# A change to a kernel

A Trainium2 kernel in raw Bass. Each change is traced through the code before it is run; then its result is given, and at the end why.

## The inputs

The reference program's inputs, by name, type and shape:

~~~text
x: float32 [32, 32, 256]
cond_2048: float32 [32, 256]
L0_cond_W_ih: float32 [256, 768]
L0_cond_W_hh: float32 [256, 768]
L0_cond_b_ih: float32 [768]
L0_cond_b_hh: float32 [768]
L0_attn_Wq: float32 [2048, 256]
L0_attn_Wk: float32 [2048, 256]
L0_attn_Wv: float32 [2048, 256]
L0_attn_Wo: float32 [256, 2048]
L0_attn_bo: float32 [256]
L0_cond2_b: float32 [256]
L0_ffn_router_w: float32 [8, 256]
L0_ffn_w1: float32 [8, 256, 128]
L0_ffn_w2: float32 [8, 256, 128]
L0_ffn_w3: float32 [8, 128, 256]
~~~

## The kernel

This version passes the check below. Parts that the changes do not touch are left out, as marked.

~~~python
from contextlib import ExitStack
import concourse.bass as bass
from concourse import mybir
F32 = mybir.dt.float32
F16 = mybir.dt.float16
U32 = mybir.dt.uint32
ALU = mybir.AluOpType
ACT = mybir.ActivationFunctionType
AX = mybir.AxisListType
P = 128
BATCH, STEPS, DIM = 32, 32, 256
TOKENS = BATCH * STEPS
KC = DIM // P
HEADS, HEAD_DIM = 32, 64
HALF = HEAD_DIM // 2
PER_GROUP = P // HALF
GROUPS = HEADS // PER_GROUP
CB = 4
CW = DIM // CB
TILE_B = P // STEPS
TILES = TOKENS // P
BH = BATCH // 2
TH = TOKENS // 2
TILES_H = TILES // 2
HP = PER_GROUP // 2
VW = PER_GROUP * HEAD_DIM
EXPERTS, FF = 8, 128
CH_GROUPS = DIM // CB
QUARTERS = 4
QB = BATCH // QUARTERS
QT = TOKENS // QUARTERS
QTILES = QT // P
TOTAL = QUARTERS * EXPERTS
HALF_FIRST = ((0, 0), (0, 1), (1, 0), (1, 1))
CHANNELS_FIRST = ((0, 0), (1, 0), (0, 1), (1, 1))
Y_PIECES = ((0, 0, BH), (0, BH, BATCH), (1, 0, QB), (1, QB, BH), (1, BH, BATCH))
Y_FIRST = 3
X2_LAST = 4 * (GROUPS - 1)
SPLIT = 256.0
STATE_SCALE = -2.0
QK_COLS = KC * 2 * DIM
V_COLS = KC * VW
WO_COLS = HP * DIM
W1_COLS = EXPERTS * KC * FF
W3_COLS = EXPERTS * DIM
RW_COLS = KC * EXPERTS
QK_AT = 0
QK1_AT = QK_AT + QK_COLS
V_AT = QK1_AT + QK_COLS
WO_AT = V_AT + V_COLS
WO_LAST_AT = QK1_AT
RW_AT = WO_AT + WO_COLS
# ... lines 53 to 55 left out
USED_COLS = W3_AT + W3_COLS
A_LOOPS = STEPS // 2
A_SPLIT, A_SPLIT_2, A_SPLIT_END = 3, 9, A_LOOPS - 2
SPLITS = A_SPLIT_END - A_SPLIT
SPLIT_STEP = -(-USED_COLS // SPLITS)
SPLIT_COLS = SPLIT_STEP * SPLITS
X_FIRST = 4
R, N, Z = range(3)
WARM = 20
KEEP_C = 4
ROT = 6
TAB_MASK = ROT * STEPS
TAB_IDENT = TAB_MASK + STEPS
TAB_IOTA = TAB_IDENT + P
TAB_COLS = TAB_IOTA + EXPERTS
def block_kernel(nc: bass.Bass, x_t, h0, w_ih, w_hh, gate_bias, w_first, w_qk, w_v, w_o, bo, tables, w_conv, conv_b, out):
    ctx = ExitStack()
    with ctx:
        def sb(name, shape, dt=F32):
            return ctx.enter_context(nc.sbuf_tensor(name, shape, dt))
        def pb(name, shape):
            return ctx.enter_context(nc.psum_tensor(name, shape, F32))
        def sem(name):
            return ctx.enter_context(nc.semaphore(name))
        ps_s = pb("ps_s", [P, 2, 512])
        ps_qk = pb("ps_qk", [P, 4, 512])
        ps_o = pb("ps_o", [P, 2, 512])
# ... lines 83 to 105 left out
        raw_o = sb("raw_o", [P, WO_COLS])
        tab = sb("tab", [P, TAB_COLS])
        bo_s = sb("bo_s", [P, KC])
        conv_bs = sb("conv_bs", [P, KC])
        k_bd = sb("k_bd", [P, 2, BATCH, PER_GROUP, STEPS])
        v_s = sb("v_s", [P, TILES, VW])
        soft = sb("soft", [P, 2, TILES_H * PER_GROUP, STEPS])
        stats = sb("stats", [P, 2, 3, TILES_H * PER_GROUP])
        turned = sb("turned", [P, 2, TILES_H * PER_GROUP, STEPS])
        p_bd = sb("p_bd", [P, 2, TILES_H * PER_GROUP, P])
        o_hi = sb("o_hi", [P, HP, TOKENS], F16)
        o_lo = sb("o_lo", [P, HP, TOKENS], F16)
        qk_cols = 2 * TOKENS
        q_s = arena[:, 0:qk_cols].rearrange("p (a b t) -> p a b t", a=2, b=BATCH)
        k_s = arena[:, qk_cols:2 * qk_cols].rearrange("p (a b t) -> p a b t", a=2, b=BATCH)
        prods = arena[:, 2 * qk_cols:4 * qk_cols].rearrange("p (u n c) -> p u n c", u=2, n=2)
        gru_room = turned[:, :, :, :].rearrange("p a r t -> p (a r t)")
        keptT, freshT = (gru_room[:, n * CW:(n + 1) * CW] for n in range(2))
        whh_half = soft[:, :, :, :].rearrange("p a r t -> p a (r t)")[:, :, 0:KC * CB * CW]
        def by_batch(a):
            return a.rearrange("p (k b) -> p k b", k=KC)
# ... lines 127 to 135 left out
        at = 3 * qk_cols
# ... lines 137 to 152 left out
        iota = tab[:, TAB_IOTA:TAB_IOTA + EXPERTS]
        def qk_w(w, at, pair, k):
            a = at + (k * 2 + pair) * DIM
            return w[:, a:a + DIM]
        def v_w(w, k):
            return w[:, V_AT + k * VW:V_AT + (k + 1) * VW]
        gate_r = ps_s[:, 0, 0:CW]
        bias_n = bias16[:, :].rearrange("p (a n c) -> p a n c", a=2, n=2)[:, :, 0, :]
        def bank_z(u):
            return ps_s[:, 1, :] if u == 0 else ps_qk[:, 3, :]
        def update(u):
            return bank_z(u)[:, CW:2 * CW]
        def gate_n(u):
            return ps_o[:, u, 0:2 * CW].rearrange("p (a c) -> p a c", a=2)
        def scores(half):
            return ps_s[:, half, :].rearrange("p (r t) -> p r t", t=STEPS)
        def sums(e):
            return ps_o[:, e % 4, :] if e % 4 < 2 else ps_qk[:, e % 4, :]
        def last_sums(q):
            return ps_qk[:, 3 - 2 * q, 0:DIM]
        def attended_in(g, half):
            return ps_s if isinstance(g, int) and (g, half) == (GROUPS - 1, 1) else ps_o
        def over(table, n):
            return table.rearrange("p (o t) -> p o t", o=1).broadcast_to([P, n, STEPS])
        h0_loaded = sem("h0_loaded")
        x_first_loaded = sem("x_first_loaded")
        wih_loaded = sem("wih_loaded")
        whh_loaded = [sem(f"whh_loaded{part}") for part in range(2)]
        none_kept = sem("none_kept")
        bias_loaded = sem("bias_loaded")
        x_loaded = sem("x_loaded")
        first_loaded = [sem(f"first_loaded{part}") for part in range(2)]
        consts_loaded = sem("consts_loaded")
        qk_loaded = sem("qk_loaded")
        v_loaded = sem("v_loaded")
        o_loaded = sem("o_loaded")
        warm_ready = sem("warm_ready")
        ones_ready = sem("ones_ready")
        bias_headed = sem("bias_headed")
        bias_ready = sem("bias_ready")
        k_diag_zeroed = sem("k_diag_zeroed")
        pool_set = sem("pool_set")
        x_ready = sem("x_ready")
        x_projected = sem("x_projected")
        reset_gates = sem("reset_gates")
        cand_gates = sem("cand_gates")
        update_gates = sem("update_gates")
        reset_ready = sem("reset_ready")
        update_ready = sem("update_ready")
        reset_done = sem("reset_done")
        cand_summed = sem("cand_summed")
# ... lines 204 to 227 left out
        scored = sem("scored")
        masked = sem("masked")
        max_ready = sem("max_ready")
        shifted = sem("shifted")
        exp_ready = sem("exp_ready")
        sum_ready = sem("sum_ready")
        rsum_ready = sem("rsum_ready")
        prob_ready = sem("prob_ready")
        prob_turned = sem("prob_turned")
        prob_spread = sem("prob_spread")
        attended = sem("attended")
        o_headed = sem("o_headed")
        o_split = sem("o_split")
        o_projected = sem("o_projected")
        conv_loaded = sem("conv_loaded")
        conv_w_headed = sem("conv_w_headed")
        conv_w_split = sem("conv_w_split")
        conv_bd_dve = sem("conv_bd_dve")
        conv_bd_pool = sem("conv_bd_pool")
# ... lines 247 to 275 left out
        def _(sp):
            sp.dma_start(bias_raw[:, :], gate_bias).then_inc(bias_loaded, 16)
            sp.dma_start(wih, w_ih).then_inc(wih_loaded, 16)
            sp.dma_start(whh[:, R], w_hh[:, R]).then_inc(whh_loaded[0], 16)
            sp.dma_start(whh[:, N:Z + 1], w_hh[:, N:Z + 1]).then_inc(whh_loaded[1], 16)
            sp.dma_start(xT[:, :, X_FIRST:STEPS, :], x_t[:, :, X_FIRST:STEPS, :]).then_inc(x_loaded, 16)
            sp.wait_ge(update_gates, 2)
            for part in range(2):
                cut = (A_SPLIT_2 - A_SPLIT) * SPLIT_STEP
                cols = slice(cut) if part == 0 else slice(cut, SPLIT_COLS)
                sp.dma_start(arena[:, cols], w_first[:, cols]).then_inc(first_loaded[part], 16)
            sp.dma_start(tab[:, :], tables).then_inc(consts_loaded, 16)
            sp.dma_start(conv_bs[:, :], conv_b).then_inc(consts_loaded, 16)
            sp.dma_start(bo_s[:, :], bo).then_inc(consts_loaded, 16)
            def load(raw, w, at, loaded):
                sp.dma_start(raw[:, :], w[bass.ds(at, 1)].rearrange("o p c -> p (o c)")).then_inc(loaded, 16)
            load(raw_qk, w_qk, 0, qk_loaded)
            load(raw_v, w_v, 0, v_loaded)
            load(raw_o, w_o, 0, o_loaded)
            sp.wait_ge(update_gates, STEPS)
            sp.dma_start(conv_raw, w_conv).then_inc(conv_loaded, 16)
            with sp.Fori(1, GROUPS - 2) as j:
                sp.wait_ge(qk_w_ready, j)
                load(raw_qk, w_qk, j, qk_loaded)
                sp.wait_ge(v_w_ready, j)
                load(raw_v, w_v, j, v_loaded)
                sp.wait_ge(o_w_ready, j + 1)
                load(raw_o, w_o, j, o_loaded)
            sp.wait_ge(v_w_ready, GROUPS - 2)
            load(raw_v, w_v, GROUPS - 2, v_loaded)
            sp.wait_ge(o_w_ready, GROUPS - 1)
            load(raw_o, w_o, GROUPS - 2, o_loaded)
            with sp.Fori(0, QUARTERS - 1) as n:
                sp.wait_ge(combined, n * EXPERTS + EXPERTS)
                sp.dma_start(out[bass.ds(n, 1)].rearrange("o q p c -> p (o q) c"), out_f[:, bass.ds(n * QTILES, QTILES), :])\
                    .then_inc(stored, 16)
            for q in range(QTILES):
                sp.wait_ge(tile_done, q + 1)
                sp.dma_start(out[QUARTERS - 1, q], out_f[:, (QUARTERS - 1) * QTILES + q, :]).then_inc(stored, 16)
            sp.wait_ge(stored, 16 * (QUARTERS - 1 + QTILES))
        @block.tensor
        def _(pe):
            def three(ps, a_hi, a_lo, b_hi, b_lo, first, last):
                pe.matmul(ps, a_lo, b_hi, start=first, stop=False)
                pe.matmul(ps, a_hi, b_lo, start=False, stop=False)
                return pe.matmul(ps, a_hi, b_hi, start=False, stop=last)
            def add_input(bank, cols, gate, u):
                for k in range(KC):
                    for c in range(CB):
                        mm = pe.matmul(bank[BATCH * c:BATCH * (c + 1), cols], x_now[:, u, k, :], wih[:, gate, k, c, :],
                                       start=False, stop=False, skip_group_check=True)
                return mm
            def add_state(bank, cols, rows, w, ks=range(KC), last=True):
                for k in ks:
                    for c in range(CB):
                        mm = pe.matmul(bank[BATCH * c:BATCH * (c + 1), cols], rows[:, k, :], w[:, k, c, :],
                                       start=False, stop=last and k == KC - 1, skip_group_check=True)
                return mm
            def gru_inputs(t, u):
                pe.wait_ge(reset_ready, t + 1)
                pe.matmul(gate_r, ones16[:, :], bias16[:, CW:2 * CW], start=True, stop=False, skip_group_check=True)
                pe.matmul(bank_z(u)[:, 0:CW], ones16[:, :], bias16[:, 3 * CW:4 * CW], start=True, stop=False, skip_group_check=True)
                pe.matmul(gate_n(u), ones16[:, :], bias_n, start=True, stop=False, skip_group_check=True)
                pe.wait_ge(x_ready, t + 1)
                add_input(ps_s[:, 0, :], slice(0, CW), R, u)
                add_input(bank_z(u), slice(0, CW), Z, u)
                add_input(ps_o[:, u, :], slice(0, CW), N, u).then_inc(x_projected, 1)
            def gru_state(t, u):
                half = whh_half.rearrange("p n (k c g) -> p n k c g", k=KC, c=CB)
                pe.wait_ge(kept_turned, t + 1)
                add_state(ps_s[:, 0, :], slice(0, CW), by_batch(keptT), half[:, 0], last=False)
                add_state(ps_o[:, u, :], slice(CW, 2 * CW), by_batch(keptT), half[:, 1], ks=range(1), last=False)
                pe.wait_ge(fresh_turned, t + 1)
                add_state(ps_s[:, 0, :], slice(0, CW), by_batch(freshT), whh[:, R]).then_inc(reset_gates, 1)
                add_state(ps_o[:, u, :], slice(CW, 2 * CW), by_batch(keptT), half[:, 1], ks=range(1, KC), last=False)
                add_state(ps_o[:, u, :], slice(CW, 2 * CW), by_batch(freshT), whh[:, N]).then_inc(cand_gates, 1)
                pe.wait_ge(state_ready, t + 1)
                add_state(bank_z(u), slice(0, CW), stateT[:, 1 - u], whh[:, Z]).then_inc(update_gates, 1)
            def project_part(pair, part, steps):
                cols = slice(part * P, part * P + P)
                for k in range(KC):
                    mm = three(ps_qk[:, 2 * pair + part, :].rearrange("p (b t) -> p b t", b=BH)[:, :, steps],
                               qk_w(w_hi, QK_AT, pair, k)[:, cols], qk_w(w_lo, QK_AT, pair, k)[:, cols],
                               hs_hi[:, k, 0:BH, steps], hs_lo[:, k, 0:BH, steps], k == 0, k == KC - 1)
                return mm
            def keep_clock(products, bank):
                for n in range(products):
                    pe.matmul(bank, warm[:, 0:P], warm[:, :], start=True, stop=True)
# ... lines 364 to 378 left out
            for part in range(2):
                mm = project_part(0, part, slice(STEPS - 2, STEPS))
            mm.then_inc(qk_projected, 1)
            pe.wait_ge(fresh_ready, STEPS + 1)
            for part in range(2):
                mm = project_part(1, part, slice(0, STEPS))
            mm.then_inc(qk_projected, 1)
            def project_qk(j, half, pairs=range(2)):
                at = QK1_AT if isinstance(j, int) and j == 1 else QK_AT
                for pair in pairs:
                    if half == 1 or (isinstance(j, int) and j == 1):
                        pe.wait_ge(qk_products, j * 4 + (2 * half + pair - 1))
                    for part in range(2):
                        for k in range(KC):
                            cols = slice(part * P, part * P + P)
                            mm = three(ps_qk[:, 2 * pair + part, :],
                                       qk_w(w_hi, at, pair, k)[:, cols], qk_w(w_lo, at, pair, k)[:, cols],
                                       hs_hi[:, k, half * BH:(half + 1) * BH, :], hs_lo[:, k, half * BH:(half + 1) * BH, :],
                                       k == 0, k == KC - 1)
                    mm.then_inc(qk_projected, 1)
            def project_v(j, pairs=range(TILES // 2)):
                for n in pairs:
                    if n >= 2:
                        pe.wait_ge(v_ready, j * 4 + (n - 1))
                    elif not (isinstance(j, int) and j == 0):
                        pe.wait_ge(o_split, j * 4 + (n - 1))
                    for h in range(2):
                        tile = 2 * n + h
                        seqs = slice(tile * TILE_B, (tile + 1) * TILE_B)
                        for k in range(KC):
                            mm = three(ps_o[:, n % 2, h * VW:(h + 1) * VW],
                                       hs_hi[:, k, seqs, :], hs_lo[:, k, seqs, :],
                                       v_w(w_hi, k), v_w(w_lo, k), k == 0, k == KC - 1)
                    mm.then_inc(v_projected, 1)
            def score(g, half):
                pe.wait_ge(k_spread, g * 2 + (half + 1))
                pe.wait_ge(qk_rotated, g * 4 + (2 * half + 2))
                for tile in range(TILES_H):
                    for part in range(2):
                        for b in range(TILE_B):
                            seq = half * BH + tile * TILE_B + b
                            mm = pe.matmul(ps_s[STEPS * b:STEPS * (b + 1), half, tile * P:(tile + 1) * P],
                                           q_s[:, part, seq, :], k_bd[:, part, seq, :, :],
                                           start=(part == 0), stop=(part == 1), skip_group_check=True)
                mm.then_inc(scored, 1)
            def attend(g, half):
                pe.wait_ge(prob_spread, g * 2 + (half + 1))
                if half == 0:
                    pe.wait_ge(v_ready, g * 4 + 4)
                for hp in range(HP):
                    if half == 1 and attended_in(g, half) is ps_o:
                        pe.wait_ge(o_split, g * 4 + (hp + 1))
                    for tile in range(TILES_H):
                        for e in range(2):
                            head = 2 * hp + e
                            mm = pe.matmul(attended_in(g, half)[HEAD_DIM * e:HEAD_DIM * (e + 1), hp, tile * P:(tile + 1) * P],
                                           v_s[:, half * TILES_H + tile, head * HEAD_DIM:(head + 1) * HEAD_DIM],
                                           p_bd[:, half, tile * PER_GROUP + head, :], start=True, stop=True,
                                           skip_group_check=True)
                    mm.then_inc(attended, 1)
            def project_o(g, order):
                pe.wait_ge(o_w_ready, g + 1)
                into, more = isinstance(g, int) and g == GROUPS - 1, isinstance(g, int) and g == GROUPS - 2
                for half, m in order:
                    if m == 0:
                        pe.wait_ge(o_split, g * 4 + (2 * half + 2))
                    for hp in range(HP):
                        at = (WO_LAST_AT if into else WO_AT) + hp * DIM + m * P
                        mm = three(ps_qk[:, 2 * m + half, :], w_hi[:, at:at + P], w_lo[:, at:at + P],
                                   o_hi[:, hp, half * TH:(half + 1) * TH], o_lo[:, hp, half * TH:(half + 1) * TH],
                                   hp == 0 and not into, hp == HP - 1 and not more)
                    mm.then_inc(o_projected, 1)
            def group(g):
                attend(g, 0)
                score(g + 1, 0)
                attend(g, 1)
                pe.wait_ge(qk_products, g * 4 + 8)
                project_o(g, HALF_FIRST)
                score(g + 1, 1)
                pe.wait_ge(qk_w_ready, g + 1)
                pe.wait_ge(x2_updated, g * 4 + 8)
                project_qk(g + 2, 0)
                pe.wait_ge(v_w_ready, g + 1)
                project_v(g + 1)
                project_qk(g + 2, 1)
# ... lines 464 to 489 left out
            def turn_residual(m, tiles):
                for tile in tiles:
                    a, b = divmod(tile % TILES_H * DIM + m * P, 512)
                    mm = pe.matmul((ps_s, ps_o)[tile // TILES_H][:, a, b:b + P], x2[:, m, tile * TILE_B:(tile + 1) * TILE_B, :],
                                   ident, start=True, stop=True)
                return mm
            def convolve(m):
                pe.wait_ge(x_split, 2 * (m + 1))
                for d in range(STEPS):
                    w = conv_bd[:, m * STEPS + d].rearrange("p c t n -> p (c t) n")
                    cols = slice(d * BATCH, (d + 1) * BATCH)
                    a, b = divmod(d * BATCH, 512)
                    mm = three(ps_qk[:, 2 * m + a, b:b + BATCH], w[:, :, 0], w[:, :, 1],
                               xc_hi[:, m, cols], xc_lo[:, m, cols], True, True)
                mm.then_inc(convolved, 1)
            def expand(n, e):
                for i, at in enumerate((W1_AT, W2_AT)):
                    for k in range(KC):
                        a = at + (e * KC + k) * FF
                        mm = three(ps_s[:, e % 2, i * QT:(i + 1) * QT], w_hi[:, a:a + FF], w_lo[:, a:a + FF],
                                   y_hi[:, k, bass.ds(n * QT, QT)], y_lo[:, k, bass.ds(n * QT, QT)], k == 0, k == KC - 1)
                mm.then_inc(expanded, 1)
            def contract(e):
                a = W3_AT + e * DIM
                for q in range(QTILES):
                    mm = three(sums(e)[:, q * DIM:(q + 1) * DIM],
                               hid_hi[:, e % 2, q * P:(q + 1) * P], hid_lo[:, e % 2, q * P:(q + 1) * P],
                               w_hi[:, a:a + DIM], w_lo[:, a:a + DIM], True, True)
                mm.then_inc(contracted, 1)
            def contract_last():
                a = W3_AT + (EXPERTS - 1) * DIM
                for q in range(QTILES):
                    three(last_sums(q), hid_hi[:, 1, q * P:(q + 1) * P], hid_lo[:, 1, q * P:(q + 1) * P],
                          w_hi[:, a:a + DIM], w_lo[:, a:a + DIM], True, True).then_inc(contracted, 1)
# ... lines 524 to 535 left out
            def route_tokens():
                pe.wait_ge(y_split, len(Y_PIECES))
                for tile in range(TILES):
                    for k in range(KC):
                        a = RW_AT + k * EXPERTS
                        mm = three(ps_qk[:, 0, tile * EXPERTS:(tile + 1) * EXPERTS],
                                   y_hi[:, k, tile * P:(tile + 1) * P], y_lo[:, k, tile * P:(tile + 1) * P],
                                   w_hi[:, a:a + EXPERTS], w_lo[:, a:a + EXPERTS], k == 0, k == KC - 1)
                mm.then_inc(routed, 1)
# ... lines 545 to 571 left out
        def _(act):
# ... lines 573 to 586 left out
            for n, (part, gate) in enumerate(((0, R), (1, N))):
                act.wait_ge(whh_loaded[part], 16)
                last = nc.scalar.activation(whh_half[:, n], whh[:, gate].rearrange("p k c g -> p (k c g)"), ACT.Copy, scale=0.5)
            last.then_inc(kept_turned, 1)
            act.wait_ge(hs_saved, 2)
            def gru_steps(i, split):
                for u in range(2):
# ... lines 594 to 603 left out
                    if split and u == 0:
                        cols = bass.ds((i - A_SPLIT) * SPLIT_STEP, SPLIT_STEP)
                        nc.scalar.activation(w_hi[:, cols], arena[:, cols], ACT.Copy, scale=SPLIT).then_inc(w_headed, 1)
                if split:
                    nc.scalar.activation(arena[:, cols], arena[:, cols], ACT.Copy, scale=SPLIT).then_inc(w_scaled, 1)
            gru_steps(0, False)
            act.wait_ge(x_loaded, 16)
# ... lines 611 to 620 left out
            act.wait_ge(state_ready, STEPS + 1)
            nc.scalar.copy(hs_hi[:, :, :, STEPS - 1], stateT[:, 1, :, :]).then_inc(last_headed, 1)
            act.wait_ge(consts_loaded, 48)
            for m in range(KC):
                nc.scalar.activation(x2[:, m, :, :], xT[:, m, 0:STEPS, :].rearrange("p t b -> p b t"), ACT.Identity,
                                     bias=bo_s[:, m:m + 1]).then_inc(x2_updated, 2)
            def spread_k(j, half, heads):
                act.wait_ge(qk_rotated, j * 4 + (2 * half + 1))
                for h in heads:
                    rows = slice(HALF * h, HALF * (h + 1))
                    last = nc.scalar.copy(k_bd[rows, :, half * BH:(half + 1) * BH, h, :],
                                          k_s[rows, :, half * BH:(half + 1) * BH, :])
                if h == PER_GROUP - 1:
                    last.then_inc(k_spread, 1)
            def exponent(g, half):
                act.wait_ge(shifted, g * 2 + (half + 1))
                nc.scalar.activation(scores(half), soft[:, half, :, :], ACT.Exp).then_inc(exp_ready, 1)
            def head_o(g, n):
                act.wait_ge(attended, g * 4 + (n + 1))
                half, hp = n // 2, n % 2
                nc.scalar.copy(o_hi[:, hp, half * TH:(half + 1) * TH], attended_in(g, half)[:, hp, :]).then_inc(o_headed, 1)
            def take_v(j, pairs=range(TILES // 2)):
                for n in pairs:
                    act.wait_ge(v_projected, j * 4 + (n + 1))
                    nc.scalar.copy(v_s[:, 2 * n:2 * n + 2, :], ps_o[:, n % 2, :]).then_inc(v_ready, 1)
            def spread_p(g, half, blocks=range(TILE_B)):
                act.wait_ge(prob_turned, g * 2 + (half + 1))
                for b in blocks:
                    part = slice(STEPS * b, STEPS * (b + 1))
                    last = nc.scalar.copy(p_bd[part, half, :, STEPS * b:STEPS * (b + 1)], turned[part, half, :, :])
                if b == TILE_B - 1:
                    last.then_inc(prob_spread, 1)
            early, late = range(PER_GROUP // 2), range(PER_GROUP // 2, PER_GROUP)
            def group(g):
                spread_k(g + 1, 1, early)
                head_o(g, 2)
                head_o(g, 3)
                exponent(g + 1, 0)
                spread_k(g + 1, 1, late)
                spread_p(g + 1, 0)
                exponent(g + 1, 1)
                for n in range(TILES // 2):
                    take_v(g + 1, range(n, n + 1))
                    spread_p(g + 1, 1, range(n, n + 1))
                spread_k(g + 2, 0, range(PER_GROUP))
                head_o(g + 1, 0)
                head_o(g + 1, 1)
            def last_groups(g):
                spread_k(g + 1, 1, early)
                spread_k(g + 1, 1, late)
                head_o(g, 2)
                head_o(g, 3)
                exponent(g + 1, 0)
                spread_p(g + 1, 0, range(1))
                take_v(g + 1, range(1))
                spread_p(g + 1, 0, range(1, 2))
                take_v(g + 1, range(1, 2))
                exponent(g + 1, 1)
                spread_p(g + 1, 0, range(2, TILE_B))
                take_v(g + 1, range(2, 4))
                spread_p(g + 1, 1)
                for n in range(4):
                    head_o(g + 1, n)
            act.wait_ge(k_diag_zeroed, 2)
            spread_k(0, 0, range(PER_GROUP))
            spread_k(0, 1, range(PER_GROUP))
            exponent(0, 0)
            spread_k(1, 0, early)
            take_v(0, range(2))
            act.wait_ge(pool_set, 1)
            spread_p(0, 0, range(TILE_B // 2))
            take_v(0, range(2, 3))
            exponent(0, 1)
            take_v(0, range(3, 4))
            spread_p(0, 0, range(TILE_B // 2, TILE_B))
            spread_k(1, 0, late)
            spread_p(0, 1)
            head_o(0, 0)
            head_o(0, 1)
            with act.Fori(0, GROUPS - 2) as g:
                group(g)
            last_groups(GROUPS - 2)
            nc.scalar.preload_act_table(ACT.Silu)
            def xc(part, m, half):
                return part[:, m, :].rearrange("p (c b) -> p c b", b=BATCH)[:, :, half * BH:(half + 1) * BH]
            for m in range(KC):
                for half in range(2):
                    act.wait_ge(x_turned, 2 * m + half + 1)
                    nc.scalar.copy(xc(xc_hi, m, half), x_turned_f[:, m, :, half * BH:(half + 1) * BH]).then_inc(x_headed, 1)
            def head_y(n):
                m, a, b = Y_PIECES[n]
                act.wait_ge(y_turned, n + 1)
                nc.scalar.activation(y_hi[:, m, a * STEPS:b * STEPS], y_turned_f[:, m, a:b, :].rearrange("p b t -> p (b t)"),
                                     ACT.Identity, bias=conv_bs[:, m:m + 1]).then_inc(y_headed, 1)
            def take_residual(half):
                act.wait_ge(residual_turned, half + 1)
                bank = (ps_s, ps_o)[half]
                nc.scalar.copy(out_f[:, half * TILES_H:(half + 1) * TILES_H, :].rearrange("p n c -> p (n c)"),
                               bank[:, :, :].rearrange("p a c -> p (a c)")).then_inc(residual_ready, 1)
            take_residual(0)
            for n in range(len(Y_PIECES)):
                head_y(n)
            def silu(n, e, first):
                act.wait_ge(expanded, n * EXPERTS + (e + 1))
                if not (first and e < 2):
                    act.wait_ge(hidden_ready, n * EXPERTS + (e - 1))
                nc.scalar.activation(gate_f[:, e % 2, :], ps_s[:, e % 2, 0:QT], ACT.Silu, scale=1.0 / SPLIT)\
                    .then_inc(silu_ready, 1)
            def head_hidden(n, e, first):
                act.wait_ge(hidden_ready, n * EXPERTS + (e + 1))
                if not (first and e < 2):
                    act.wait_ge(contracted, n * EXPERTS + (e - 1))
                nc.scalar.copy(hid_hi[:, e % 2, :], hid_f[:, e % 2, :]).then_inc(hidden_headed, 1)
            def quarter(n, first=False):
                for e in range(EXPERTS):
                    silu(n, e, first)
                    if first and e == 2:
                        act.wait_ge(margin_ready, 1)
                        nc.scalar.activation(route[:, :, 1:2], route[:, :, 0:1], ACT.Tanh, scale=0.5 / SPLIT)\
                            .then_inc(odds_ready, 1)
                    head_hidden(n, e, first)
                    if first and e == 0:
                        take_residual(1)
# ... lines 744 to 747 left out
        def _(dve):
# ... lines 749 to 751 left out
            for c in range(CB):
                rows = slice(BATCH * c, BATCH * (c + 1))
                nc.vector.memset(ones16[rows, rows], 1.0).then_inc(ones_ready, 1)
            nc.vector.memset(keptT, 0.0).then_inc(none_kept, 1)
            nc.vector.memset(fresh[:, :], 0.0).then_inc(fresh_ready, 1)
# ... lines 757 to 805 left out
            def wide(a, half):
                return stats[:, half, a, :].rearrange("p (r o) -> p r o", o=1).broadcast_to([P, rows, STEPS])
            def softmax_front(g, half):
                dve.wait_ge(scored, g * 2 + (half + 1))
                nc.vector.tensor_tensor(scores(half), scores(half), over(mask, rows), ALU.add).then_inc(masked, 1)
                dve.wait_ge(masked, g * 2 + (half + 1))
                nc.vector.tensor_reduce(stats[:, half, 0, :], scores(half), AX.X, ALU.max).then_inc(max_ready, 1)
                dve.wait_ge(max_ready, g * 2 + (half + 1))
                nc.vector.tensor_tensor(soft[:, half, :, :], scores(half), wide(0, half), ALU.subtract).then_inc(shifted, 1)
            def normalize(g, half):
                dve.wait_ge(exp_ready, g * 2 + (half + 1))
                nc.vector.tensor_reduce(stats[:, half, 1, :], scores(half), AX.X, ALU.add).then_inc(sum_ready, 1)
                dve.wait_ge(sum_ready, g * 2 + (half + 1))
                nc.vector.reciprocal(stats[:, half, 2, :], stats[:, half, 1, :]).then_inc(rsum_ready, 1)
                dve.wait_ge(rsum_ready, g * 2 + (half + 1))
                nc.vector.tensor_tensor(soft[:, half, :, :], scores(half), wide(2, half), ALU.mult)\
                    .then_inc(prob_ready, 1)
            def turn_probs(g, half):
                dve.wait_ge(prob_ready, g * 2 + (half + 1))
                nc.vector.transpose(turned[:, half, :, :], soft[:, half, :, :]).then_inc(prob_turned, 1)
            def softmax_back(g, half):
                normalize(g, half)
                turn_probs(g, half)
            def tail_o(g, n):
                half, hp = n // 2, n % 2
                dve.wait_ge(o_headed, g * 4 + (n + 1))
                cols = slice(half * TH, (half + 1) * TH)
                nc.vector.tensor_tensor(o_lo[:, hp, cols], attended_in(g, half)[:, hp, :], o_hi[:, hp, cols], ALU.subtract)\
                    .then_inc(o_split, 1)
            def add_o(g, n, order):
                half, m = order[n]
                dve.wait_ge(o_projected, g * 4 + (n + 1))
                part = x2[:, m, half * BH:(half + 1) * BH, :].rearrange("p b t -> p (b t)")
                nc.vector.scalar_tensor_tensor(part, ps_qk[:, 2 * m + half, :], 1.0 / (SPLIT * SPLIT * STATE_SCALE), part,
                                               ALU.mult, ALU.add).then_inc(x2_updated, 1)
            def spread_conv():
                dve.wait_ge(conv_w_split, 1)
                dve.wait_ge(scored, 2 * GROUPS)
                rows = slice(STEPS * (CB - 1), P)
                nc.vector.tensor_copy(conv_bd[rows, :, CB - 1], conv_w[rows, :, :, :]).then_inc(conv_bd_dve, 1)
            def group(g):
                softmax_front(g + 1, 0)
                tail_o(g, 2)
                tail_o(g, 3)
                normalize(g + 1, 0)
                dve.wait_ge(x2_updated, g * 4 + 4)
                for n in range(4):
                    add_o(g, n, HALF_FIRST)
                turn_probs(g + 1, 0)
                softmax_front(g + 1, 1)
                rotate(g + 2, 0, 0)
                softmax_back(g + 1, 1)
                rotate(g + 2, 0, 1)
                rotate(g + 2, 1, 0)
                rotate(g + 2, 1, 1)
                tail_o(g + 1, 0)
                tail_o(g + 1, 1)
            def last_groups(g):
                softmax_front(g + 1, 0)
                tail_o(g, 2)
                tail_o(g, 3)
                softmax_back(g + 1, 0)
                softmax_front(g + 1, 1)
                softmax_back(g + 1, 1)
                spread_conv()
                for n in range(4):
                    tail_o(g + 1, n)
# ... lines 873 to 893 left out
            def turn_x(m, half, updates):
                seqs = slice(half * BH, (half + 1) * BH)
                dve.wait_ge(x2_updated, X2_LAST + updates)
                nc.vector.transpose(x_turned_f[:, m, :, seqs].rearrange("p c b -> p b c"), x2[:, m, seqs, :]).then_inc(x_turned, 1)
            def tail_x(m, half):
                seqs = slice(half * BH, (half + 1) * BH)
                dve.wait_ge(x_headed, 2 * m + half + 1)
                nc.vector.tensor_tensor(xc_lo[:, m, :].rearrange("p (c b) -> p c b", b=BATCH)[:, :, seqs], x_turned_f[:, m, :, seqs],
                                        xc_hi[:, m, :].rearrange("p (c b) -> p c b", b=BATCH)[:, :, seqs], ALU.subtract)\
                    .then_inc(x_split, 1)
            def turn_y(n):
                m, a, b = Y_PIECES[n]
                dve.wait_ge(convolved, m + 1)
                nc.vector.transpose(y_turned_f[:, m, a:b, :],
                                    ps_qk[:, 2 * m:2 * m + 2, :].rearrange("p a (c b) -> p b (a c)", b=BATCH)[:, a:b, :])\
                    .then_inc(y_turned, 1)
            def tail_y(n):
                m, a, b = Y_PIECES[n]
                cols = slice(a * STEPS, b * STEPS)
                dve.wait_ge(y_headed, n + 1)
                nc.vector.scalar_tensor_tensor(y_lo[:, m, cols], y_turned_f[:, m, a:b, :].rearrange("p b t -> p (b t)"),
                                               conv_bs[:, m:m + 1], y_hi[:, m, cols], ALU.add, ALU.subtract).then_inc(y_split, 1)
# ... lines 916 to 938 left out
            def find_top():
                dve.wait_ge(routed, 1)
                nc.vector.tensor_copy(logits[:, :, :], ps_qk[:, 0, 0:TILES * EXPERTS].rearrange("p (q e) -> p q e", q=TILES))
                dve.drain()
                for q in range(TILES):
                    nc.vector.max(top[:, q, :], logits[:, q, :])
                dve.drain()
                nc.vector.tensor_tensor(route[:, :, 0:1], top[:, :, 0:1], top[:, :, 1:2], ALU.subtract)\
                    .then_inc(margin_ready, 1)
            def find_places():
                for q in range(TILES):
                    nc.vector.max_index(top_at[:, q, :], top[:, q, :], logits[:, q, :]).then_inc(top_found, 1)
                dve.wait_ge(top_found, TILES)
                nc.vector.tensor_copy(top_f[:, :, :], top_at[:, :, :]).then_inc(top_cast, 1)
            def share():
                dve.wait_ge(odds_ready, 1)
                nc.vector.tensor_scalar(route[:, :, 2:3], route[:, :, 1:2], 0.5 / SPLIT, 0.5 / SPLIT, ALU.mult, ALU.add)
                nc.vector.tensor_scalar(route[:, :, 3:4], route[:, :, 1:2], -0.5 / SPLIT, 0.5 / SPLIT, ALU.mult, ALU.add)\
                    .then_inc(shares_ready, 1)
            def choose():
                dve.wait_ge(top_cast, 1)
                def every_expert(a):
                    return a.rearrange("p q (s o) -> p q s o", o=1).broadcast_to([P, TILES, 2, EXPERTS])
# ... lines 962 to 972 left out
            def hidden(n, e, first):
                dve.wait_ge(silu_ready, n * EXPERTS + (e + 1))
                if not (first and e < 2):
                    dve.wait_ge(hidden_split, n * EXPERTS + (e - 1))
                nc.vector.scalar_tensor_tensor(hid_f[:, e % 2, :], ps_s[:, e % 2, QT:2 * QT], 1.0 / SPLIT,
                                               gate_f[:, e % 2, :], ALU.mult, ALU.mult).then_inc(hidden_ready, 1)
            def tail_hidden(n, e):
                dve.wait_ge(hidden_headed, n * EXPERTS + (e + 1))
                nc.vector.tensor_tensor(hid_lo[:, e % 2, :], hid_f[:, e % 2, :], hid_hi[:, e % 2, :], ALU.subtract)\
                    .then_inc(hidden_split, 1)
            def combine(n, e, contracted_by, first, tiles=range(QTILES)):
# ... lines 984 to 993 left out
                if QTILES - 1 in tiles:
                    last.then_inc(combined, 1)
            def first_quarter():
                hidden(0, 0, True)
# ... lines 998 to 1020 left out
            def quarter(n):
                for e in range(EXPERTS):
                    hidden(n, e, False)
                    at = (n, e - 2) if e >= 2 else (n - 1, EXPERTS + e - 2)
                    combine(*at, n * EXPERTS + (e - 1), False, range(1))
                    tail_hidden(n, e)
                    combine(*at, n * EXPERTS + (e - 1), False, range(1, QTILES))
# ... lines 1028 to 1033 left out
                tile = (QUARTERS - 1) * QTILES + q
                dve.wait_ge(contracted, TOTAL + q)
                nc.vector.scalar_tensor_tensor(out_f[:, tile, :], last_sums(q),
                                               pick[:, tile, 2, EXPERTS - 1:EXPERTS], out_f[:, tile, :],
                                               ALU.mult, ALU.add).then_inc(tile_done, 1)
        @block.gpsimd
        def _(pool):
            nc.gpsimd.memset(split_by[:, :], SPLIT).then_inc(hs_saved, 2)
            nc.gpsimd.memset(xT[:, :, STEPS:STEPS + 2, :], 0.0).then_inc(o_w_ready, 1)
            nc.gpsimd.memset(p_bd[:, :, :, :], 0.0).then_inc(pool_set, 1)
            for part in range(2):
                nc.gpsimd.memset(k_bd[:, part, :, :, :], 0.0).then_inc(k_diag_zeroed, 1)
            pool.wait_ge(k_diag_zeroed, 2)
            def split_state(t, u):
                now = bass.ds(t, 1)
                pool.wait_ge(state_ready, t + 2)
                hi = hs_hi[:, :, :, now].rearrange("p k b o -> p k (b o)")
                lo = hs_lo[:, :, :, now].rearrange("p k b o -> p k (b o)")
                nc.gpsimd.tensor_copy(hi, stateT[:, u, :, :]).then_inc(hs_hi_saved, 1)
                pool.wait_ge(hs_hi_saved, t + 1)
                nc.gpsimd.tensor_tensor(lo, stateT[:, u, :, :], hi, ALU.subtract).then_inc(hs_saved, 1)
            with pool.Fori(0, A_SPLIT + 1) as i:
                for u in range(2):
                    split_state(i * 2 + u, u)
            with pool.Fori(A_SPLIT + 1, A_SPLIT_END + 1) as i:
# ... lines 1059 to 1062 left out
                pool.wait_ge(w_scaled, i - A_SPLIT)
                nc.gpsimd.tensor_tensor(w_lo[:, cols], arena[:, cols], w_hi[:, cols], ALU.subtract).then_inc(w_split, 1)
            split_state(STEPS - 2, 0)
            def add_products(j, half, pair):
                n = 2 * half + pair
                pool.wait_ge(qk_products, j * 4 + (n + 1))
                into = (k_s, q_s)[pair][:, :, half * BH:(half + 1) * BH, :].rearrange("p a b t -> p a (b t)")
                both = prods[:, pair, :, :].rearrange("p n (a c) -> p n a c", a=2)
                nc.gpsimd.tensor_tensor(into, both[:, 0], both[:, 1], ALU.add).then_inc(qk_rotated, 1)
            def split_weights(raw, at, order, ready):
                cols = raw.shape[1]
                head, tail = w_hi[:, at:at + cols], w_lo[:, at:at + cols]
                by = split_by[:, 0:1].broadcast_to([P, cols])
                nc.gpsimd.tensor_tensor(head, raw[:, :], by, ALU.mult).then_inc(w_headed, 1)
                pool.wait_ge(w_headed, order)
                nc.gpsimd.tensor_tensor(raw[:, :], raw[:, :], by, ALU.mult).then_inc(w_scaled, 1)
                pool.wait_ge(w_scaled, order)
                nc.gpsimd.tensor_tensor(tail, raw[:, :], head, ALU.subtract).then_inc(ready, 1)
            def products(j, half):
                for pair in range(2):
                    add_products(j, half, pair)
            def split_qk(j, order):
                pool.wait_ge(qk_loaded, (j - 1) * 16)
                pool.wait_ge(qk_projected, 4 if isinstance(j, int) and j == 2 else j * 4)
                split_weights(raw_qk, QK_AT, order, qk_w_ready)
            def group(g, order, last=False):
                pool.wait_ge(v_loaded, g * 16 + 16)
                pool.wait_ge(v_projected, g * 4 + 4)
                split_weights(raw_v, V_AT, order + 1, v_w_ready)
                pool.wait_ge(o_loaded, g * 16 + 16)
                pool.wait_ge(o_projected, g * 4 + 4)
                split_weights(raw_o, WO_AT, order + 2, o_w_ready)
                if last:
                    pool.wait_ge(conv_loaded, 16)
                    pool.wait_ge(x2_updated, 4)
                    nc.gpsimd.tensor_copy(conv_w[:, :, :, 0], conv_raw).then_inc(conv_w_headed, 1)
                products(g + 2, 0)
                if last:
                    pool.wait_ge(conv_w_headed, 1)
                    nc.gpsimd.tensor_tensor(conv_w[:, :, :, 1], conv_raw, conv_w[:, :, :, 0], ALU.subtract).then_inc(conv_w_split, 1)
                products(g + 2, 1)
                if not last:
                    split_qk(g + 3, order + 3)
            def last_weights(g, order):
                pool.wait_ge(v_loaded, g * 16 + 16)
                pool.wait_ge(v_projected, g * 4 + 4)
                split_weights(raw_v, V_AT, order + 1, v_w_ready)
                pool.wait_ge(o_loaded, g * 16 + 16)
                split_weights(raw_o, WO_LAST_AT, order + 2, o_w_ready)
# ... lines 1112 to 1130 left out
def _tables(np):
# ... lines 1132 to 1135 left out
    for pair, scale in enumerate((1.0 / (SPLIT * STATE_SCALE), HEAD_DIM ** -0.5 / (SPLIT * STATE_SCALE))):
        for n, table in enumerate((cos, sin, -sin)):
            at = (3 * pair + n) * STEPS
            t[:, at:at + STEPS] = np.tile(table * np.float32(scale), (P // HALF, 1))
# ... lines 1140 to 1144 left out
def kernel(**inputs):
# ... lines 1146 to 1153 left out
    def state_rows(w):
        return w.reshape(CB, KC, 32, -1).transpose(0, 2, 1, 3).reshape(P, KC, -1)
# ... lines 1156 to 1163 left out
    for part in range(2):
# ... lines 1165 to 1169 left out
    def rotary_rows(w):
        return w.reshape(GROUPS, PER_GROUP, 2, HALF, DIM).transpose(0, 2, 1, 3, 4).reshape(GROUPS, DIM, DIM)
    def row_chunks(w):
        return con(np.stack([state_rows(m.T) for m in w]).reshape(GROUPS, P, -1))
# ... lines 1174 to 1176 left out
    def up(w):
        return w.reshape(EXPERTS, KC, P, FF).transpose(2, 0, 1, 3).reshape(P, W1_COLS)
# ... lines 1179 to 1194 left out
    args = [nc.dram_tensor(f"{n}_dram", v.shape, mybir.dt.from_np(v.dtype), kind="ExternalInput").ap()
            for n, v in arrays.items()]
    out = nc.dram_tensor("out_dram", (QUARTERS, QTILES, P, DIM), F32, kind="ExternalOutput").ap()
# ... lines 1198 to 1201 left out
~~~

## The check

Each version is built for the chip and then run in the instruction-level simulator with its race detector on. The run must end, and the outputs must be finite and agree with the reference within bounds. A version can fail by a data race, a semaphore race, a deadlock, NaN or inf, wrong values, a read of memory that it has not written, or a refusal by the build. The simulator fills memory that was never written with NaN and refuses most reads of bytes that still belong to an earlier tile.

## Change 1, to the kernel above

~~~diff
--- before.py
+++ after.py
@@ -112,7 +112,6 @@
         soft = sb("soft", [P, 2, TILES_H * PER_GROUP, STEPS])
         stats = sb("stats", [P, 2, 3, TILES_H * PER_GROUP])
         turned = sb("turned", [P, 2, TILES_H * PER_GROUP, STEPS])
-        p_bd = sb("p_bd", [P, 2, TILES_H * PER_GROUP, P])
         o_hi = sb("o_hi", [P, HP, TOKENS], F16)
         o_lo = sb("o_lo", [P, HP, TOKENS], F16)
         qk_cols = 2 * TOKENS
@@ -172,6 +171,10 @@
             return ps_qk[:, 3 - 2 * q, 0:DIM]
         def attended_in(g, half):
             return ps_s if isinstance(g, int) and (g, half) == (GROUPS - 1, 1) else ps_o
+        def attended_part(g, half, bank):
+            return attended_in(g, half)[:, bank, :].rearrange("p (h n q) -> p h n q", h=HP, q=STEPS)
+        def part_o(o, half, bank):
+            return o[:, :, half * TH:(half + 1) * TH].rearrange("p h (n a q) -> p h n a q", a=2, q=STEPS)[:, :, :, bank, :]
         def over(table, n):
             return table.rearrange("p (o t) -> p o t", o=1).broadcast_to([P, n, STEPS])
         h0_loaded = sem("h0_loaded")
@@ -191,7 +194,6 @@
         bias_headed = sem("bias_headed")
         bias_ready = sem("bias_ready")
         k_diag_zeroed = sem("k_diag_zeroed")
-        pool_set = sem("pool_set")
         x_ready = sem("x_ready")
         x_projected = sem("x_projected")
         reset_gates = sem("reset_gates")
@@ -234,7 +236,7 @@
         rsum_ready = sem("rsum_ready")
         prob_ready = sem("prob_ready")
         prob_turned = sem("prob_turned")
-        prob_spread = sem("prob_spread")
+        attended_first = sem("attended_first")
         attended = sem("attended")
         o_headed = sem("o_headed")
         o_split = sem("o_split")
@@ -401,7 +403,7 @@
                     if n >= 2:
                         pe.wait_ge(v_ready, j * 4 + (n - 1))
                     elif not (isinstance(j, int) and j == 0):
-                        pe.wait_ge(o_split, j * 4 + (n - 1))
+                        pe.wait_ge(o_split, j * 4)
                     for h in range(2):
                         tile = 2 * n + h
                         seqs = slice(tile * TILE_B, (tile + 1) * TILE_B)
@@ -422,20 +424,25 @@
                                            start=(part == 0), stop=(part == 1), skip_group_check=True)
                 mm.then_inc(scored, 1)
             def attend(g, half):
-                pe.wait_ge(prob_spread, g * 2 + (half + 1))
                 if half == 0:
                     pe.wait_ge(v_ready, g * 4 + 4)
-                for hp in range(HP):
-                    if half == 1 and attended_in(g, half) is ps_o:
-                        pe.wait_ge(o_split, g * 4 + (hp + 1))
+                elif attended_in(g, half) is ps_o:
+                    pe.wait_ge(o_split, g * 4 + 2)
+                pe.wait_ge(prob_turned, g * 2 + (half + 1))
+                for first in range(0, TILE_B, 2):
+                    if first > 0:
+                        pe.wait_ge(attended_first, g * 2 + (half + 1))
                     for tile in range(TILES_H):
-                        for e in range(2):
-                            head = 2 * hp + e
-                            mm = pe.matmul(attended_in(g, half)[HEAD_DIM * e:HEAD_DIM * (e + 1), hp, tile * P:(tile + 1) * P],
-                                           v_s[:, half * TILES_H + tile, head * HEAD_DIM:(head + 1) * HEAD_DIM],
-                                           p_bd[:, half, tile * PER_GROUP + head, :], start=True, stop=True,
-                                           skip_group_check=True)
-                    mm.then_inc(attended, 1)
+                        for head in range(PER_GROUP):
+                            hp, e = divmod(head, 2)
+                            for b in range(first, first + 2):
+                                rows = slice(STEPS * b, STEPS * (b + 1))
+                                at = (hp * TILES_H + tile) * 2 * STEPS + first // 2 * STEPS
+                                mm = pe.matmul(attended_in(g, half)[HEAD_DIM * e:HEAD_DIM * (e + 1), b % 2, at:at + STEPS],
+                                               v_s[rows, half * TILES_H + tile, head * HEAD_DIM:(head + 1) * HEAD_DIM],
+                                               turned[rows, half, tile * PER_GROUP + head, :], start=True, stop=True,
+                                               skip_group_check=True)
+                    mm.then_inc(*((attended, 2) if first > 0 else (attended_first, 1)))
             def project_o(g, order):
                 pe.wait_ge(o_w_ready, g + 1)
                 into, more = isinstance(g, int) and g == GROUPS - 1, isinstance(g, int) and g == GROUPS - 2
@@ -637,19 +644,12 @@
                 nc.scalar.activation(scores(half), soft[:, half, :, :], ACT.Exp).then_inc(exp_ready, 1)
             def head_o(g, n):
                 act.wait_ge(attended, g * 4 + (n + 1))
-                half, hp = n // 2, n % 2
-                nc.scalar.copy(o_hi[:, hp, half * TH:(half + 1) * TH], attended_in(g, half)[:, hp, :]).then_inc(o_headed, 1)
+                half, bank = n // 2, n % 2
+                nc.scalar.copy(part_o(o_hi, half, bank), attended_part(g, half, bank)).then_inc(o_headed, 1)
             def take_v(j, pairs=range(TILES // 2)):
                 for n in pairs:
                     act.wait_ge(v_projected, j * 4 + (n + 1))
                     nc.scalar.copy(v_s[:, 2 * n:2 * n + 2, :], ps_o[:, n % 2, :]).then_inc(v_ready, 1)
-            def spread_p(g, half, blocks=range(TILE_B)):
-                act.wait_ge(prob_turned, g * 2 + (half + 1))
-                for b in blocks:
-                    part = slice(STEPS * b, STEPS * (b + 1))
-                    last = nc.scalar.copy(p_bd[part, half, :, STEPS * b:STEPS * (b + 1)], turned[part, half, :, :])
-                if b == TILE_B - 1:
-                    last.then_inc(prob_spread, 1)
             early, late = range(PER_GROUP // 2), range(PER_GROUP // 2, PER_GROUP)
             def group(g):
                 spread_k(g + 1, 1, early)
@@ -657,11 +657,9 @@
                 head_o(g, 3)
                 exponent(g + 1, 0)
                 spread_k(g + 1, 1, late)
-                spread_p(g + 1, 0)
                 exponent(g + 1, 1)
                 for n in range(TILES // 2):
                     take_v(g + 1, range(n, n + 1))
-                    spread_p(g + 1, 1, range(n, n + 1))
                 spread_k(g + 2, 0, range(PER_GROUP))
                 head_o(g + 1, 0)
                 head_o(g + 1, 1)
@@ -671,14 +669,10 @@
                 head_o(g, 2)
                 head_o(g, 3)
                 exponent(g + 1, 0)
-                spread_p(g + 1, 0, range(1))
                 take_v(g + 1, range(1))
-                spread_p(g + 1, 0, range(1, 2))
                 take_v(g + 1, range(1, 2))
                 exponent(g + 1, 1)
-                spread_p(g + 1, 0, range(2, TILE_B))
                 take_v(g + 1, range(2, 4))
-                spread_p(g + 1, 1)
                 for n in range(4):
                     head_o(g + 1, n)
             act.wait_ge(k_diag_zeroed, 2)
@@ -687,14 +681,10 @@
             exponent(0, 0)
             spread_k(1, 0, early)
             take_v(0, range(2))
-            act.wait_ge(pool_set, 1)
-            spread_p(0, 0, range(TILE_B // 2))
             take_v(0, range(2, 3))
             exponent(0, 1)
             take_v(0, range(3, 4))
-            spread_p(0, 0, range(TILE_B // 2, TILE_B))
             spread_k(1, 0, late)
-            spread_p(0, 1)
             head_o(0, 0)
             head_o(0, 1)
             with act.Fori(0, GROUPS - 2) as g:
@@ -827,10 +817,9 @@
                 normalize(g, half)
                 turn_probs(g, half)
             def tail_o(g, n):
-                half, hp = n // 2, n % 2
+                half, bank = n // 2, n % 2
                 dve.wait_ge(o_headed, g * 4 + (n + 1))
-                cols = slice(half * TH, (half + 1) * TH)
-                nc.vector.tensor_tensor(o_lo[:, hp, cols], attended_in(g, half)[:, hp, :], o_hi[:, hp, cols], ALU.subtract)\
+                nc.vector.tensor_tensor(part_o(o_lo, half, bank), attended_part(g, half, bank), part_o(o_hi, half, bank), ALU.subtract)\
                     .then_inc(o_split, 1)
             def add_o(g, n, order):
                 half, m = order[n]
@@ -1040,7 +1029,6 @@
         def _(pool):
             nc.gpsimd.memset(split_by[:, :], SPLIT).then_inc(hs_saved, 2)
             nc.gpsimd.memset(xT[:, :, STEPS:STEPS + 2, :], 0.0).then_inc(o_w_ready, 1)
-            nc.gpsimd.memset(p_bd[:, :, :, :], 0.0).then_inc(pool_set, 1)
             for part in range(2):
                 nc.gpsimd.memset(k_bd[:, part, :, :, :], 0.0).then_inc(k_diag_zeroed, 1)
             pool.wait_ge(k_diag_zeroed, 2)
~~~

### Trace

1. Inventory, in diff order.
   - `p_bd` goes.
   - `attended_part` and `part_o` come: views of a PSUM bank and of `o_hi`/`o_lo`.
   - `pool_set` and `prob_spread` go, `attended_first` comes.
   - `project_v` waits `o_split` at `j * 4` for n = 0 and 1.
   - `attend` becomes K=32 matmuls from `v_s` and `turned`, bank `b % 2`, in two passes.
   - `head_o` and `tail_o` go by bank.
   - `spread_p` and its calls go from ACT, in `group`, `last_groups` and the prologue.
   - The Pool memset of `p_bd` goes.

2. Is the output layout right? TILES_H = 4, HP = 2, STEPS = 32. `at = (hp * TILES_H + tile) * 2 * STEPS + first // 2 * STEPS` gives hp*256 + tile*64 + (first/2)*32. First: hp 0, tile 0, first 0 gives 0. Middle: hp 1, tile 1, first 2 gives 352. Last: hp 1, tile 3, first 2 gives 480, ending at 512, the bank's end. `attended_part` splits 512 into h=2, n=8, q=32, so n = 2*tile + first/2. `part_o` sends (n, bank, q) to column n*64 + bank*32 + q = tile*128 + 32*(first + bank) + q. With b = first + b%2 that is tile*128 + 32b + q, the column that the old block diagonal filled. Sixteen slots per bank cover all 512 columns on both 64-partition halves, so nothing unwritten is read.

3. Is the product the same? The old `p_bd[part, half, :, STEPS * b:STEPS * (b + 1)]` held `turned[part, half, :, :]` and zeros elsewhere, so output block b summed only over rows 32b..32b+31. The new operands take exactly those rows of `v_s` and of `turned`. The values agree. Each matmul has `start=True, stop=True` and accumulates nothing, so clearing the bank's written-bits harms no earlier slot.

4. Operand legality. lhsT is [32, 64] and rhs [32, 32], both fp32, both starting at 0/32/64/96; output starts at partition 0 or 64. The Trainium skill (TensorE) permits row starts 0/32/64/96, with the column tile from the output's start. It does not spell out a 32-row by 64-column tile, so the builder's view of that shape remains a small risk. `tail_o` has three free dimensions on `o_lo` (2, 8, 32), and the three-tensor Vector form takes three-dimensional patterns, with partitions carried separately. All operand shapes are [128, 2, 8, 32]; only one input is PSUM. Output is fp16 in SBUF.

5. Do different row tiles meet in one bank? The Trainium skill (PSUM) says two row tiles may not write one bank at the same time. Pass 0: b=0 writes bank 0, b=1 bank 1. Pass 2: b=2 bank 0, b=3 bank 1. Row tiles 0 and 2 share bank 0, and between them stands `pe.wait_ge(attended_first, g * 2 + (half + 1))`. That semaphore rises by 1 at the end of each first pass: attend (0,0) reaches 1 and waits 1; (0,1) reaches 2 and waits 2; (3,1) waits 8; (7,1) waits 16. The increment is on the last matmul, and matmuls complete in program order, so it covers row tile 0 too. Column tiles e=0 and e=1 of one row tile may share a bank.

6. Between calls: attend(g,1) pass 0 reuses `ps_o` bank 0 after attend(g,0) row tile 2. `pe.wait_ge(o_split, g * 4 + 2)` needs both tails of half 0, which need both heads, which need `attended`. Both banks are therefore free, which matters since each pass now touches both. For (7,1) the target is `ps_s`; the wait on `prob_turned` 16 follows `prob_ready`, which follows the last reads of `scores(1)`; `scores(0)` was finished earlier on the same DVE chain.

7. attend(g,0) writes both banks over V projections. `pe.wait_ge(v_ready, g * 4 + 4)` covers all four copies. In the other direction, project_v(g+1) n=0 writes bank 0, which now carries parts of both hp; `o_split` >= 4(g+1) means all four tails of g have ended. For g=0 that is 4.

8. Count of `attended`: 2 per attend. After (0,0) 2, (0,1) 4, (7,1) 32. `head_o(g, n)` waits 4g+n+1: n=0 waits 1, n=1 waits 2, both met by the step to 2; n=2 and 3 are met by 4. No wait for half 1 can be met by half 0. One producer engine, increments in order, so no semaphore race shows. An increment of 2 already occurs on activations and memsets.

9. With `spread_p` gone, PE reads `turned` itself. Can DVE overwrite it too soon? turn_probs(g+1,0) comes after `tail_o(g, 2)`, whose `o_headed` 4g+3 needs `attended` 4g+3, reached only after attend(g,1). Both halves' reads have ended. Middle trip g=3: `attended` 16 precedes the transposes for group 4. In `last_groups`, tails 2 and 3 also precede `softmax_back(g + 1, 0)`. The first write over `keptT`/`freshT` has the same readers as before.

10. Other orders, with `prob_spread` gone.
   - score(g+1,0) overwrites `scores(0)`: PE has just passed `prob_turned` 2g+1, after DVE's reads. Half 1 follows attend(g,1) and 2g+2.
   - `k_bd` half 0 is rewritten by `spread_k(g + 2, 0, ...)` after `exponent(g + 1, 0)`, so after `scored`. Half 1 is rewritten at the start of group(g), after head_o(g,0), which follows score(g,1) on PE.
   - `v_s` is rewritten by take_v(g+1) after `head_o(g, 3)`, so after attend(g,1).
   - `soft` is rewritten by softmax_front(g+1) after a new `scored`, itself behind `prob_turned`.

11. `o_hi` and `o_lo`: project_o waits `o_split` g*4 + 2*half + 2 at m=0, both banks of the half, so both hp are complete though each copy fills half of each. head_o(g+1,0) now writes both hp slices; attend(g+1,0) follows project_o(g) on PE and `attended` needs its completion. Banks between ACT and DVE: tail_o(g,0) reads bank 0 while head_o(g,1) reads bank 1; tail_o(g,1) starts after `o_headed` for n=1.

12. Deadlock? project_v n=0 waits one more tail: `tail_o(g, 3)` directly follows `tail_o(g, 2)`, and its `head_o(g, 3)` directly follows `head_o(g, 2)`, both fed by one step of `attended`. attend(g,1) waits tails 0 and 1 of g, which end DVE's group and need only attend(g,0). In `last_groups` ACT takes all four V copies before head_o(7,0), and V projection waits only 28, from group 6. No cycle is found. PE's own last-group order is in left-out lines.

13. Removed block waits: `act.wait_ge(pool_set, 1)` guarded only `p_bd`; Pool's `k_diag_zeroed` increments remain, as does ACT's wait of 2. Left-out lines (aliases, `last_groups` on PE, later phases) cannot be checked for an overwrite of `turned`.

14. Weighing: layout, counts and reuse orders close. The riskiest new access is row tiles 2 and 3 writing banks that row tiles 0 and 1 wrote, closed by `pe.wait_ge(attended_first, g * 2 + (half + 1))`; next is PE's direct read of `turned`, closed by the tail waits before `turn_probs`. The remaining doubt is the builder's view of the 32-by-64 tile and the unseen lines. The forecast is a pass.

Verdict before the run: it passes the check (chance of passing: 85 in 100).

### Result

The version passed the check. It also gave the right result on a Trainium2 chip.

## Why change 1 passed

A near version failed with a data race:

~~~text
PsumBankConflict: PSUM bank conflict (core 0): DVE READ(ps_o) and the earlier Activation READ(ps_o) both use PSUM bank 6, partitions 0-31, and nothing orders them: the earlier instruction is Activation instruction #182 and engine DVE is only synchronized with Activation instructions through #181.
Prior Instruction I-2299 : ACT TensorCopy wait:S[attended]>=2 out=[dt.float16@o_hi_set+1024:[[2048, 128], [32, 2], [64, 8], [1, 32]]] in=[dt.float32@ps_o_set+256:[[1024, 128], [512, 2], [1, 256]]]  update:S[o_headed]++1
[cut]
~~~

From that version to this one:

~~~diff
--- before.py
+++ after.py
@@ -172,9 +172,8 @@
         def attended_in(g, half):
             return ps_s if isinstance(g, int) and (g, half) == (GROUPS - 1, 1) else ps_o
-        def attended_part(g, half, hp):
-            cols = slice(hp * TH // 2, (hp + 1) * TH // 2)
-            return attended_in(g, half)[:, :, cols].rearrange("p a (n q) -> p a n q", q=STEPS)
-        def part_o(o, half, hp):
-            return o[:, hp, half * TH:(half + 1) * TH].rearrange("p (n a q) -> p a n q", a=2, q=STEPS)
+        def attended_part(g, half, bank):
+            return attended_in(g, half)[:, bank, :].rearrange("p (h n q) -> p h n q", h=HP, q=STEPS)
+        def part_o(o, half, bank):
+            return o[:, :, half * TH:(half + 1) * TH].rearrange("p h (n a q) -> p h n a q", a=2, q=STEPS)[:, :, :, bank, :]
         def over(table, n):
             return table.rearrange("p (o t) -> p o t", o=1).broadcast_to([P, n, STEPS])
@@ -646,6 +645,6 @@
             def head_o(g, n):
                 act.wait_ge(attended, g * 4 + (n + 1))
-                half, hp = n // 2, n % 2
-                nc.scalar.copy(part_o(o_hi, half, hp), attended_part(g, half, hp)).then_inc(o_headed, 1)
+                half, bank = n // 2, n % 2
+                nc.scalar.copy(part_o(o_hi, half, bank), attended_part(g, half, bank)).then_inc(o_headed, 1)
             def take_v(j, pairs=range(TILES // 2)):
                 for n in pairs:
@@ -819,7 +818,7 @@
                 turn_probs(g, half)
             def tail_o(g, n):
-                half, hp = n // 2, n % 2
+                half, bank = n // 2, n % 2
                 dve.wait_ge(o_headed, g * 4 + (n + 1))
-                nc.vector.tensor_tensor(part_o(o_lo, half, hp), attended_part(g, half, hp), part_o(o_hi, half, hp), ALU.subtract)\
+                nc.vector.tensor_tensor(part_o(o_lo, half, bank), attended_part(g, half, bank), part_o(o_hi, half, bank), ALU.subtract)\
                     .then_inc(o_split, 1)
             def add_o(g, n, order):
~~~

Two engines may not use one PSUM bank in the same 32 partitions at once, reads included; the message and the Trainium skill (PSUM) both say so. DVE's `dve.wait_ge(o_headed, g * 4 + (n + 1))` orders `tail_o(g, 0)` only behind `head_o(g, 0)`, so Activation may already be in `head_o(g, 1)`. Safety therefore rests on the two calls using different banks. `attended_in(g, half)[:, bank, :]`, with `half, bank = n // 2, n % 2`, gives that: bank 0 for n = 0, bank 1 for n = 1. When DVE reaches bank 1, `o_headed` covers Activation's read of it.

The near version split the work by `hp`, and `attended_in(g, half)[:, :, cols]` took 256 columns of both banks. Its I-2299 waits `attended` >= 2 and reads `ps_o_set+256` with `[512, 2], [1, 256]`, which is `head_o(0, 1)` over both banks. DVE was synchronized only through #181, likely `head_o(0, 0)`, so its reader is likely `tail_o(0, 0)`. The columns are disjoint but bank 6 is shared. The old code took `[:, hp, :]`, one bank per call.

Among PE writes, b = 0 and b = 2 share bank 0 from different row tiles; the wait on `attended_first` separates them.

The trace in hindsight. The forecast was right. Step 11 decided it: "tail_o(g,0) reads bank 0 while head_o(g,1) reads bank 1", the very pair that failed in the near version, though step 14 ranked the row tiles and `turned` as riskier. The pass settles the builder's acceptance of the 32-by-64 tile left open in step 4, and the right result on the chip agrees. Steps 12 and 13 left PE's last-group order and the unseen uses of `turned` to left-out lines; the run found no fault there.

To carry over. When a producer's layout over PSUM banks changes, recheck every pipelined pair of readers on different engines: call n on one engine and call n + 1 on the other must use different banks (or quadrants) or be ordered, even if both only read disjoint columns.
